# A change to a kernel

A Trainium2 kernel in raw Bass. Each change is traced through the code before it is run; then its result is given, and at the end why.

## The inputs

From the reference program:

~~~python
kernel_name = 'mk_seq_postln_d2_jaxref_r8_fa46b1'
~~~

The reference program's inputs, by name, type and shape:

~~~text
L0_attn_x: float32 [2, 2048, 256]
L0_attn_W_in: float32 [256, 1216]
L0_attn_W_out: float32 [512, 256]
L0_attn_dt_bias: float32 [64]
L0_attn_A_log: float32 [64]
L0_attn_D_param: float32 [64]
L0_attn_B_bias: float32 [64, 64]
L0_attn_C_bias: float32 [64, 64]
L0_attn_rope_freqs: float32 [64, 32]
L0_attn_norm_w: float32 [512]
L0_ffn_gate_w: float32 [256, 8]
L0_ffn_w1: float32 [8, 256, 224]
L0_ffn_w2: float32 [8, 224, 256]
L0_ffn_w3: float32 [8, 256, 224]
L0_ffn_sw1: float32 [256, 224]
L0_ffn_sw2: float32 [224, 256]
L0_ffn_sw3: float32 [256, 224]
L0_ffn_expert_bias: float32 [8]
L1_attn_ln_w: float32 [256]
L1_attn_ln_b: float32 [256]
L1_attn_W_in: float32 [256, 768]
L1_attn_b_in: float32 [768]
L1_attn_W_out: float32 [256, 256]
L1_attn_b_out: float32 [256]
L1_ffn_gate_w: int32 [1024, 256]
L1_ffn_gate_scale: float32 [1024]
L1_ffn_up_w: int32 [1024, 256]
L1_ffn_up_scale: float32 [1024]
L1_ffn_down_w: int32 [256, 1024]
L1_ffn_down_scale: float32 [256]
~~~

## The kernel

This version passes the check below. Parts that the changes do not touch are left out, as marked.

~~~python
import math
from contextlib import ExitStack
import concourse.bass as bass
from concourse import mybir
F32 = mybir.dt.float32
F32R = mybir.dt.float32r
BF16 = mybir.dt.bfloat16
ALU = mybir.AluOpType
ACT = mybir.ActivationFunctionType
BATCH, SEQ, DM = 2, 2048, 256
TOK = BATCH * SEQ
P = 128
KT = DM // P
L = 128
NC = SEQ // L
CT = BATCH * L
NH, HD, NS = 64, 8, 64
DI = NH * HD
NB = 4
HB = NH // NB
NG = HB // 2
NQ = HB // 4
QA = NH // 4
MAGIC = 12582912.0
# ... lines 25 to 27 left out
def at_least(e, sem, t, per, n, beside=None):
    v = t * per + n
    if isinstance(v, int) and v <= 0:
        return
    if beside is not None:
        e.wait_ge(beside, 1)
    e.wait_ge(sem, v)
def spread(ap, n):
    return bass.AP(tensor=ap.tensor, offset=ap.offset, ap=[list(z) for z in ap.ap] + [[0, n]])
def repeat(ap, n):
    pairs = [list(z) for z in ap.ap]
    return bass.AP(tensor=ap.tensor, offset=ap.offset, ap=[pairs[0], [0, n]] + pairs[1:])
def skew(ap, by):
    pairs = [list(z) for z in ap.ap]
    pairs[-2][0] += by
    return bass.AP(tensor=ap.tensor, offset=ap.offset, ap=pairs)
def on_all_partitions(ap):
    return bass.AP(tensor=ap.tensor, offset=ap.offset, ap=[[0, P]] + [list(z) for z in ap.ap])
def two_step_loop(e, body, steps, first=2, last=0):
    for t in range(first):
        body(t, t % 2)
    with e.Fori(first // 2, (steps - last) // 2) as j:
        body(j * 2, 0)
        body(j * 2 + 1, 1)
    for t in range(steps - last, steps):
        body(t, t % 2)
def project_and_decay(nc, held, I, W):
    with ExitStack() as ctx:
        def sb(name, shape, dt=F32):
            return ctx.enter_context(nc.sbuf_tensor("p0_" + name, shape, dt))
        def ps(name, n=512):
            return ctx.enter_context(nc.psum_tensor("p0_" + name, [P, n], F32))
# ... lines 60 to 62 left out
        S = {n: signal(nc, held, "p0_" + n) for n in names}
# ... lines 64 to 69 left out
        bias = sb("bias", [P, NH])
# ... lines 71 to 90 left out
        phi = sb("phi", [NH, CT])
# ... lines 92 to 96 left out
        pieces = sb("pieces", [NH, 2, 3, CT], BF16)
        negs = sb("negs", [NH, 2, 3, CT], BF16)
# ... lines 99 to 106 left out
        wu = sb("wu", [P, 2, BATCH, DI])
# ... lines 108 to 110 left out
        ph_ps = ps("ph_ps")
# ... lines 112 to 116 left out
        def _(e):
# ... lines 118 to 132 left out
            def store(t, p):
# ... lines 134 to 161 left out
            def step(t, p, more=True):
                store(t, p)
                if more:
                    load(t + 2, p)
# ... lines 166 to 181 left out
            def step(t, p):
                if not (isinstance(t, int) and t < 2):
                    at_least(e, stored[p], (t - p) , 8 * NST, 0)
                at_least(e, S["piece_ok"], t, 3, 3)
                e.tensor_tensor(negs[:, p, :, :], repeat(none[:, :], 3), pieces[:, p, :, :], ALU.subtract).then_inc(S["neg_ok"], 1)
                at_least(e, S["u_ok"], t, 2, 2)
                at_least(e, S["w_ok"], t, 1, 1)
                for b in range(BATCH):
                    e.tensor_tensor(wu[:, p, b, :].rearrange("p (h d) -> p h d", d=HD),
                                    u[:, p, b, :].rearrange("p (h d) -> p h d", d=HD),
                                    spread(w[:, b, :], HD), ALU.mult).then_inc(S["wu_ok"], 1)
# ... lines 193 to 271 left out
        def _(e):
            e.wait_ge(S["prep"], 7)
            e.tensor_scalar(nA_bc[:, :], nA_bc[:, :], -1.0, None, ALU.mult).then_inc(S["prep"], 1)
            e.tensor_scalar(nA_hm[:, :], nA_hm[:, :], -1.0, None, ALU.mult).then_inc(S["prep"], 1)
            e.wait_ge(S["prep"], 9)
            def step(t, p):
# ... lines 278 to 318 left out
                e.tensor_tensor(f1[:, :], phi[:, :], pp[:, p, 0, :], ALU.subtract).then_inc(S["f_ok"], 1)
# ... lines 320 to 327 left out
                for n in range(2):
                    e.tensor_tensor(expo[:, n, :, :], cum_ps[:, n * 2 * NH:(n + 1) * 2 * NH].rearrange("p (b h) -> p b h", b=BATCH),
                                    repeat(nA_bc[:, :], BATCH), ALU.mult).then_inc(S["sufA_ok"], 1)
                for b in range(BATCH):
                    at_least(e, S["xs_mm"], t, 2, b + 1)
                    at_least(e, S["dt_ok"], t, 1, 1)
                    e.tensor_tensor(u[:, p, b, :].rearrange("p (h d) -> p h d", d=HD),
                                    xs_ps[b][:, :].rearrange("p (h d) -> p h d", d=HD),
                                    spread(dt[:, b, :], HD), ALU.mult).then_inc(S["u_ok"], 1)
# ... lines 337 to 341 left out
            two_step_loop(e, step, NC)
def state_space_scan(nc, held, I, W):
    T = NB * NC
    with ExitStack() as ctx:
        def sb(name, shape, dt=F32):
# ... lines 347 to 359 stand in the diff
        mask4 = sb("mask4", [P, 4, P], BF16)
        ind = sb("ind", [15, 4])
        turn = sb("turn", [P, 1])
# ... lines 363 to 375 stand in the diff
        wu = sb("wu", [P, 2, BATCH, HB * HD])
        dec = sb("dec", [P, 2, NG * BATCH])
        et = sb("et", [P, 2, CT])
        uexp = sb("uexp", [P, 2, BATCH, HB, 32])
        mg = sb("mg", [P, 2, 512])
        rn = sb("rn", [P, 2, 4, 512])
        ab = sb("ab", [P, 4, 512])
        sn = sb("sn", [P, 2, NG, CT])
        cs = sb("cs", [P, 2, NG, CT])
        pc = sb("pc", [P, 2, 2, CT])
# ... lines 386 to 400 stand in the diff
        def _(e):
            e.dma_start(ident[:, :], I["c_ident"]).then_inc(S["const_in"], 16)
            e.dma_start(maskf[:, :], I["c_mask"]).then_inc(S["const_in"], 16)
            e.dma_start(ind[:, :], I["c_ind"]).then_inc(S["const_in"], 16)
            e.dma_start(turn[:, :], I["c_turn"]).then_inc(S["const_in"], 16)
# ... lines 406 to 479 stand in the diff
            e.memset(quart[:, :], math.pi / 2).then_inc(S["zeroed"], 1)
# ... lines 481 to 539 stand in the diff
                        for half in range(2):
                            m = e.matmul(sc_ps[half][:, (g * 2 + b) * L:(g * 2 + b + 1) * L],
                                         BR[half * 64:half * 64 + 64, 2 * q + g, b * L:(b + 1) * L],
# ... lines 543 to 616 stand in the diff
                e.activation(ab[:, n, :], rn[:, p, n, :], ACT.Abs).then_inc(S["abs_ok"], 1)
            def sines(t, p, n):
                at_least(e, S["prodB"], t, 2 * NG, -2 * NG)
                at_least(e, S["prodC"], t, 2 * NG, -2 * NG)
                e.activation(sn[:, p, 2 * n:2 * n + 2, :].rearrange("p g t -> p (g t)"), rn[:, p, n, :], ACT.Sin,
                             scale=turn[:, :]).then_inc(S["sin_ok"], 1)
# ... lines 623 to 638 stand in the diff
                        shifted(t + 2, q - 2)
                    if q < 3 and ahead:
# ... lines 641 to 649 stand in the diff
            for n in range(4):
                sines(0, 0, n)
# ... lines 652 to 664 stand in the diff
            for k in range(NB):
                e.wait_ge(freq_in[k], 16)
                e.tensor_copy(fa[:, 0, :], freq[:, k, :]).then_inc(S["fq"], 1)
                e.wait_ge(S["fq"], 5 * k + 1)
                e.scalar_tensor_tensor(out=freq[:, k, :], in0=fa[:, 0, :], scalar=less[:, 0:1], in1=freq[:, k, :],
                                       op0=ALU.mult, op1=ALU.add).then_inc(S["fq"], 1)
                e.wait_ge(S["fq"], 5 * k + 2)
                e.tensor_copy(fa[:, 1, :], freq[:, k, :]).then_inc(S["fq"], 1)
                e.wait_ge(S["fq"], 5 * k + 3)
# ... lines 674 to 680 stand in the diff
                          ).then_inc(S["prep"], 1)
# ... lines 682 to 722 stand in the diff
                at_least(e, dec_in[p], t - p, 16, 32)
                at_least(e, S["yi_mm"], t, U, U)
                e.tensor_tensor(yx[:, p, :], yx_ps, et[:, p, :], ALU.mult).then_inc(S["yx_ok"], 1)
                at_least(e, S["yx_ok"], t, 1, 1)
# ... lines 727 to 766 stand in the diff
def norm_tiles(sb, n=""):
    return dict(st=sb(f"ln{n}_st", [P, BATCH, 6]), mv=sb(f"ln{n}_mv", [P, BATCH, 2]), ve=sb(f"ln{n}_ve", [P, BATCH]),
                rs=sb(f"ln{n}_rs", [P, BATCH]), go=sb(f"ln{n}_go", [P, 1]))
def norm_vector(e, S, N, t, src, dst, free):
    at_least(e, S["ln_out"], t, 2, 0)
    for b in range(BATCH):
        e.bn_stats(N["st"][:, b, :], src[:, b, :]).then_inc(S["ln_stat"], 1)
# ... lines 774 to 781 left out
    for b in range(BATCH):
        e.tensor_scalar(dst[:, b, :], src[:, b, :], N["mv"][:, b, 0:1], N["rs"][:, b:b + 1], ALU.subtract, ALU.mult
# ... lines 784 to 787 left out
def tokens_of(ap, t):
    return ap[bass.ds(t, 1), :, :, :].rearrange("c b l d -> (c l) b d")
def turned_of(ap, t):
    return ap[bass.ds(t, 1), :, :, :].rearrange("c p k t -> (c p) k t")
# ... lines 792 to 794 left out
class Phase:
    def __init__(self, nc, ctx, held, prefix, names, pairs):
        self.nc, self.ctx, self.prefix = nc, ctx, prefix
        self.S = {n: signal(nc, held, f"{prefix}_{n}") for n in names.split()}
        for n in pairs.split():
            self.S[n] = [signal(nc, held, f"{prefix}_{n}{p}") for p in range(2)]
    def sb(self, name, shape, dt=F32):
        return self.ctx.enter_context(self.nc.sbuf_tensor(f"{self.prefix}_{name}", shape, dt))
    def ps(self, name):
        return self.ctx.enter_context(self.nc.psum_tensor(f"{self.prefix}_ps_{name}", [P, 512], F32))
def finish_mixer(nc, held, I, W):
    with ExitStack() as ctx:
        F = Phase(nc, ctx, held, "p2", "const_in prep fold xs_mm z_mm silu_ok mix_ok g_ok g2_ok o_mm ms_ok rms_ok xr_ok tr_mm xt_ok "
                  + " ".join(norm_names()), "x_in stored")
        S, sb, ps = F.S, F.sb, F.ps
# ... lines 810 to 832 left out
        def _(e):
# ... lines 834 to 850 left out
            def store(t, p):
                at_least(e, S["ln_out"], t, 2, 2)
                e.dma_start(tokens_of(W["x1"], t), x1[:, p, :, :]).then_inc(S["stored"][p], 16)
                at_least(e, S["xt_ok"], t, 1, 1)
                e.dma_start(turned_of(W["x1T"], t), x1T[:, p, :, :]).then_inc(S["stored"][p], 16)
# ... lines 856 to 863 left out
            def step(t, p):
                at_least(e, S["ms_ok"], t, 1, 1)
                e.tensor_tensor(rms[:, :], ms[:, :], mhalf[:, :], ALU.pow).then_inc(S["rms_ok"], 1)
                norm_pool(e, S, N, t, mhalf)
            two_step_loop(e, step, NC)
        @block.tensor
        def _(e):
# ... lines 871 to 873 left out
            def turn(t, p):
# ... lines 875 to 975 left out
def mixture_of_experts(nc, held, I, W):
    E, HID = 8, 224
    HH = HID // 2
    with ExitStack() as ctx:
        F = Phase(nc, ctx, held, "p3", "const_in prep gate_mm gmax_ok gexp_ok gsum_ok score_ok sb_ok top_ok topi_ok topf_ok eq_ok wt_ok "
                  "wtT_mm wtT_ok sbc_mm xin_ok a_mm b_mm silu_ok h_ok o_mm xr_ok tr_mm xt_ok " + " ".join(norm_names()), "x_in stored")
        S, sb, ps = F.S, F.sb, F.ps
# ... lines 983 to 988 left out
        row = sb("row", [E, E, P])
# ... lines 990 to 1009 left out
        g_ps = ps("g")
        s_ps = [ps(f"s{n}") for n in range(2)]
        a_ps, b_ps = [ps(f"a{n}") for n in range(2)], [ps(f"b{n}") for n in range(2)]
# ... lines 1013 to 1016 left out
        def _(e):
# ... lines 1018 to 1029 left out
            def store(t, p):
                at_least(e, S["ln_out"], t, 2, 2)
                e.dma_start(tokens_of(W["x2"], t), x2[:, p, :, :]).then_inc(S["stored"][p], 16)
# ... lines 1033 to 1059 left out
            def scores(t, x):
                at_least(e, S["wtT_ok"], t, 1, 1)
                at_least(e, S["xin_ok"], t, E, x - 2)
                e.matmul(s_ps[x % 2][:, 0:CT], row[:, x - 1, :], wtT[:, :], start=True, stop=True
                         ).then_inc(S["sbc_mm"], 1)
# ... lines 1065 to 1122 left out
            def step(t, p, last=False):
                for x in range(X):
                    at_least(e, S["a_mm"], t, X, x + 1)
                    at_least(e, S["h_ok"], t, X, x - 1)
                    i = (p + x) % 2
                    e.activation(sa[:, i, :, :].rearrange("p n t -> p (n t)"), a_ps[i][0:HH, :], ACT.Silu).then_inc(S["silu_ok"], 1)
                    if x == 3 and not last:
                        gate(t + 1)
                    if x == 7 and not last:
                        copy_scores(t + 1)
# ... lines 1133 to 1227 left out
def key_value_product(nc, held, I, W):
    with ExitStack() as ctx:
        F = Phase(nc, ctx, held, "p4", "const_in prep hn_tr hT_ok q_mm q_ok q_rot q_done k_mm v_mm kb_ok vb_ok k_rot kr_ok kk_ok kn_ok "
                  "kv_ok A_mm A_ok A_out " + " ".join(norm_names()), "x_in stored")
        S, sb, ps = F.S, F.sb, F.ps
# ... lines 1233 to 1251 left out
        kk = sb("kk", [P, DM])
# ... lines 1253 to 1279 left out
            def store(t, p):
                at_least(e, S["q_done"], t, 2, 2)
                e.dma_start(turned_of(W["q"], t), qo[:, p, :, :]).then_inc(S["stored"][p], 16)
# ... lines 1283 to 1293 left out
            def step(t, p, last=False):
                if not last:
                    norm_pool(e, S, N, t + 1, mhalf)
                at_least(e, S["kk_ok"], t, 2, 2)
                at_least(e, S["A_mm"], t, 1, 0)
                e.tensor_tensor(kni[:, :], kn[:, :], mhalf[:, :], ALU.pow).then_inc(S["kn_ok"], 1)
# ... lines 1300 to 1450 left out
def output_and_ffn(nc, held, I, W):
    HI = 1024
    NI = HI // P
    NU = NI // 2
    with ExitStack() as ctx:
        F = Phase(nc, ctx, held, "p5", "const_in prep deq WA_ok Y_mm s1_ok xr_ok tr_mm xt_ok xh_ok xl_ok g_mm u_mm silu_ok h_ok hh_ok hl_ok "
                  "o_mm xm_ok xs_ok kept "
                  + " ".join(norm_names()) + " " + " ".join("b" + n for n in norm_names()), "x_in stored")
        S, sb, ps = F.S, F.sb, F.ps
# ... lines 1460 to 1463 left out
        wg, wu, wd = sb("wg", [P, KT, HI]), sb("wu", [P, KT, HI]), sb("wd", [P, NI, DM])
        gs, us = sb("gs", [P, NI]), sb("us", [P, NI])
        ds = sb("ds", [P, DM])
# ... lines 1467 to 1489 left out
        g_ps, u_ps = [ps(f"g{n}") for n in range(2)], [ps(f"u{n}") for n in range(2)]
# ... lines 1491 to 1493 left out
        def _(e):
# ... lines 1495 to 1509 left out
            def store(t, p):
                at_least(e, S["bln_out"], t, 2, 2)
                e.dma_start(W["out"].rearrange("b (c l) d -> c b l d", l=L)[bass.ds(t, 1), :, :, :].rearrange("c b l d -> (c l) b d"),
                            x4[:, p, :, :]).then_inc(S["stored"][p], 16)
# ... lines 1514 to 1560 left out
        def _(e):
# ... lines 1562 to 1572 left out
            def turn(t, p):
# ... lines 1574 to 1604 left out
            def step(t, p, last=False):
                later = not (isinstance(t, int) and t == 0)
# ... lines 1607 to 1664 left out
        def _(e):
# ... lines 1666 to 1717 left out
            def step(t, p, last=False):
                later = not (isinstance(t, int) and t == 0)
# ... lines 1720 to 1723 left out
                if later:
# ... lines 1725 to 1729 left out
                if later:
# ... lines 1731 to 1735 left out
            with e.Fori(1, NC // 2 - 1) as j:
# ... lines 1737 to 1742 left out
def build(nc, I, out):
    def scratch(name, shape, dt=F32):
        return nc.dram_tensor("scratch_" + name, shape, dt, kind="Internal").ap()
    W = {"bc": scratch("bc", (NC, 192, CT)), "phi": scratch("phi", (NC, 3, NH, CT), BF16),
# ... lines 1747 to 1753 stand in the diff
    for phases in ((project_and_decay, state_space_scan), (finish_mixer, mixture_of_experts), (key_value_product, output_and_ffn)):
        held = []
        for phase in phases:
            phase(nc, held, I, W)
        nc.clear_and_free_semaphores(held)
        nc.all_engine_barrier()
def laid_out(x):
# ... lines 1761 to 1763 left out
    A["xT"] = np.ascontiguousarray(x["L0_attn_x"].reshape(TOK, DM).T)
# ... lines 1765 to 1772 left out
    A["A_hm"] = x["L0_attn_A_log"].reshape(QA, 4).T.reshape(NH, 1)
# ... lines 1774 to 1793 left out
    freq = np.zeros((NB, P, NG, P), f)
    less = np.zeros((P, 2), f)
    for n, (i, j) in enumerate(pairs):
        less[n * HB:(n + 1) * HB, 0] = -1.0 if j >= 1 else 0.0
        less[n * HB:(n + 1) * HB, 1] = -1.0 if j >= 2 else 0.0
        for h in range(NH):
            k, g, half = h // HB, h % HB // 2, h % 2
# ... lines 1801 to 1803 left out
    freq = freq.reshape(NB, P, NG * P)
    A["freq"] = freq
    beta = np.zeros((NB, P, 4, NG), f)
    for n, b in enumerate((x["L0_attn_B_bias"], x["L0_attn_C_bias"])):
        for h in range(NH):
            k, g, half = h // HB, h % HB // 2, h % 2
# ... lines 1810 to 1825 left out
    cols = np.concatenate([e, o, o, e, rest])
# ... lines 1827 to 1848 left out
    arrays, I = {}, {}
    for name, a in laid_out({k: _np.asarray(v) for k, v in inputs.items()}).items():
        arrays[f"in_{name}"] = a
        I[name] = nc.dram_tensor(f"in_{name}", a.shape, _mybir.dt.from_np(a.dtype), kind="ExternalInput").ap()
# ... lines 1853 to 1856 left out
~~~

## The check

Each version is built for the chip and then run in the instruction-level simulator with its race detector on. The run must end, and the outputs must be finite and agree with the reference within bounds. A version can fail by a data race, a semaphore race, a deadlock, NaN or inf, wrong values, a read of memory that it has not written, or a refusal by the build. The simulator fills memory that was never written with NaN and refuses most reads of bytes that still belong to an earlier tile.

## Change 1, to the kernel above

~~~diff
--- before.py
+++ after.py
@@ -347,13 +347,13 @@
             return ctx.enter_context(nc.sbuf_tensor("p1_" + name, shape, dt))
         def ps(name):
             return ctx.enter_context(nc.psum_tensor("p1_ps_" + name, [P, 512], F32))
-        names = ("const_in fq freq_out prep zeroed ph_mm mg_ok rn_ok abs_ok sin_ok cos_ok prodC rotC prodB rotB tr_mm bt_ok sc_mm g_mm d_ok "
-                 "m_ok yi_mm yx_mm ns_mm ustage st_dec st_ok yx_ok y_ok").split()
+        names = ("const_in beta_in bc_in bcp_ok fq prep zeroed ph_mm mg_ok rn_ok abs_ok sin_ok cos_ok prodC rotC prodB rotB tr_mm bt_ok "
+                 "sc_mm g_mm d_ok m_ok yi_mm yx_mm ns_mm ustage st_dec st_ok yx_ok y_ok").split()
         S = {n: signal(nc, held, "p1_" + n) for n in names}
         def sem2(n):
             return [signal(nc, held, f"p1_{n}{p}") for p in range(2)]
         freq_in = [signal(nc, held, f"p1_freq_in{k}") for k in range(NB)]
-        trig_in, rot_in, dec_in, y_out = sem2("trig_in"), sem2("rot_in"), sem2("dec_in"), sem2("y_out")
+        trig_in, rest_in, dec_in, y_out = sem2("trig_in"), sem2("rest_in"), sem2("dec_in"), sem2("y_out")
         ident = sb("ident", [P, P])
         identb = sb("identb", [P, P], BF16)
         maskf = sb("maskf", [P, P])
@@ -363,13 +363,11 @@
         quart = sb("quart", [P, 1])
         one = sb("one", [P, HD])
         phi = sb("phi", [P, 2, CT], BF16)
-        fp = sb("fp", [P, 2, NG * P], BF16)
-        freq = sb("freq", [P, NB, NG * P])
         fa = sb("fa", [P, 2, NG * P], BF16)
-        fo = sb("fo", [P, NB, NG * P], BF16)
+        fp = sb("fp", [P, NB, NG * P], BF16)
         less = sb("less", [P, 2])
-        beta = sb("beta", [P, 2, 4, NG])
-        bc = sb("bc", [P, 2, 4, CT])
+        beta = sb("beta", [P, NB, 4, NG])
+        bc = sb("bc", [P, 4, CT])
         GR = sb("GR", [15, 2, 4, NQ * CT], BF16)
         GL = sb("GL", [15, 2, NQ * CT], BF16)
         u_in = sb("u_in", [P, 2, BATCH, HB * HD])
@@ -386,15 +384,16 @@
         pb = sb("pb", [P, 2, 2, CT])
         CR = sb("CR", [P, NG, CT])
         BR = sb("BR", [P, NG, CT])
-        BT = sb("BT", [P, 2, 4, P])
+        BT = sb("BT", [P, NQ, 4, P])
         D = sb("D", [P, 4, 512])
-        M = sb("M", [P, 4, 512])
-        ST = sb("ST", [P, NQ, BATCH, 2, 32])
+        M = sb("M", [P, 2 * NQ, 512])
+        ST = sb("ST", [P, NB, NQ, BATCH, 2, 32])
         yx = sb("yx", [P, 2, CT])
         y = sb("y", [P, 2, CT])
-        ph_ps, bt_ps, y_ps, ns_ps = (ps(n) for n in ("ph", "bt", "y", "ns"))
+        freq = sn[:, :, :, :].rearrange("p a g t -> p (a g t)").rearrange("p (k n) -> p k n", k=NB)
+        c_ps, b_ps, turn_ps, y_ps, ns_ps, g_ps = (ps(n) for n in ("c", "b", "turn", "y", "ns", "g"))
         yi_ps, yx_ps = y_ps[:, 0:CT], y_ps[:, CT:2 * CT]
-        g_ps, sc_ps = ([ps(f"{n}{i}") for i in range(2)] for n in ("g", "sc"))
+        sc_ps = [ps(f"sc{i}") for i in range(2)]
         block = ctx.enter_context(nc.Block())
         U = NQ * BATCH
         @block.sync
@@ -406,74 +405,69 @@
             e.dma_start(less[:, :], I["c_less"]).then_inc(S["const_in"], 16)
             for k in range(NB):
                 e.dma_start(freq[:, k, :], I["freq"][k, :, :]).then_inc(freq_in[k], 16)
-            for k in range(NB):
-                e.wait_ge(S["fq"], 5 * k + 5)
-                e.dma_start(W["freq"][k, :, :], fo[:, k, :]).then_inc(S["freq_out"], 16)
-            e.wait_ge(S["freq_out"], 16 * NB)
+            e.dma_start(beta[:, :, :, :], I["beta"].rearrange("k p a g -> p k a g")).then_inc(S["beta_in"], 16)
             e.wait_ge(S["prep"], 5)
-            def store(t, p):
-                e.dma_start(W["y"][bass.ds(t, 1), :, :].rearrange("c r t -> (c r) t"), y[:, p, :]).then_inc(y_out[p], 16)
-            def load_trig(k, c, t, p):
+            def store(p, k, c):
+                e.dma_start(W["y"][bass.ds(c + k * NC, 1), :, :].rearrange("c r t -> (c r) t"), y[:, p, :]).then_inc(y_out[p], 16)
+            def load_bc(c):
+                at_least(e, S["bcp_ok"], c, 2, 0)
+                for n, row in ((1, 32), (0, 0), (2, 96), (3, 128)):
+                    for h in range(2):
+                        e.dma_start(bc[h * 64:(h + 1) * 64, n, :],
+                                    W["bc"][bass.ds(c, 1), row:row + 64, :].rearrange("c r t -> (c r) t")).then_inc(S["bc_in"], 16)
+            def load_trig(t, k, c):
+                p = k % 2
                 at_least(e, S["ph_mm"], t, 4, -4)
                 cc = bass.ds(c, 1)
                 for a, r in enumerate((3, 3, 2)):
-                    src = W["phi"].rearrange("c a (k h) t -> c a k h t", k=NB)[cc, a, :, :, :][:, bass.ds(k, 1), :, :]
-                    src = src.rearrange("c k h t -> (c k h) t")
+                    src = W["phi"].rearrange("c a (k h) t -> c a k h t", k=NB)[cc, a, k, :, :]
+                    src = src.rearrange("c h t -> (c h) t")
                     e.dma_start(phi[48 * a:48 * a + HB * r, p, :],
                                 bass.AP(tensor=src.tensor, offset=src.offset, ap=[[0, r]] + [list(z) for z in src.ap])
                                 ).then_inc(trig_in[p], 16)
-                e.dma_start(fp[:, p, :], W["freq"][bass.ds(k, 1), :, :].rearrange("k r m -> (k r) m")).then_inc(trig_in[p], 16)
-            def load_rest(k, c, t, p):
-                kk, cc = bass.ds(k, 1), bass.ds(c, 1)
-                at_least(e, S["rotB"], t, NG, -NG)
-                at_least(e, S["rotC"], t, NG, -NG)
-                for n, row in ((1, 32), (0, 0), (2, 96), (3, 128)):
-                    for h in range(2):
-                        e.dma_start(bc[h * 64:(h + 1) * 64, p, n, :],
-                                    W["bc"][cc, row:row + 64, :].rearrange("c r t -> (c r) t")).then_inc(rot_in[p], 16)
-                e.dma_start(beta[:, p, :, :], I["beta"][kk, :, :, :].rearrange("k p a g -> (k p) a g")).then_inc(rot_in[p], 16)
+            def load_rest(t, k, c):
+                p = k % 2
+                cc = bass.ds(c, 1)
                 at_least(e, S["g_mm"], t, U, -U, S["prep"])
                 for a in range(3):
                     e.dma_start(GR[a:a + 1, p, :, :],
-                                W["pieces"][cc, a, :, :].rearrange("c (h k q) t -> c k h (q t)", h=4, k=NB)[:, kk, :, :]
-                                .rearrange("c k h n -> (c k) h n")).then_inc(rot_in[p], 16)
+                                W["pieces"][cc, a, :, :].rearrange("c (h k q) t -> c k h (q t)", h=4, k=NB)[:, k, :, :]).then_inc(rest_in[p], 16)
                     e.dma_start(GL[3 + 4 * a:7 + 4 * a, p, :],
-                                W["negs"][cc, a, :, :].rearrange("c (h k q) t -> c k h (q t)", h=4, k=NB)[:, kk, :, :]
-                                .rearrange("c k h n -> (c k h) n")).then_inc(rot_in[p], 16)
+                                W["negs"][cc, a, :, :].rearrange("c (h k q) t -> c k h (q t)", h=4, k=NB)[:, k, :, :]
+                                .rearrange("c h n -> (c h) n")).then_inc(rest_in[p], 16)
                 at_least(e, S["ustage"], t, U, -U)
                 at_least(e, S["ns_mm"], t, NQ, -NQ)
-                e.dma_start(u_in[:, p, :, :], W["u"][cc, :, :, :].rearrange("c b l (k d) -> c k l b d", k=NB)[:, kk, :, :, :]
-                            .rearrange("c k l b d -> (c k l) b d")).then_inc(rot_in[p], 16)
-                e.dma_start(wu[:, p, :, :], W["wu"][cc, :, :, :].rearrange("c b l (k d) -> c k l b d", k=NB)[:, kk, :, :, :]
-                            .rearrange("c k l b d -> (c k l) b d")).then_inc(rot_in[p], 16)
-            def load_last(t, p):
+                e.dma_start(u_in[:, p, :, :], W["u"][cc, :, :, :].rearrange("c b l (k d) -> c k l b d", k=NB)[:, k, :, :, :]
+                            .rearrange("c l b d -> (c l) b d")).then_inc(rest_in[p], 16)
+                e.dma_start(wu[:, p, :, :], W["wu"][cc, :, :, :].rearrange("c b l (k d) -> c k l b d", k=NB)[:, k, :, :, :]
+                            .rearrange("c l b d -> (c l) b d")).then_inc(rest_in[p], 16)
+            def load_last(t, k, c):
+                p = k % 2
                 at_least(e, S["y_ok"], t, 1, -1)
                 if not (isinstance(t, int) and t < 2):
-                    store(t - 2, p)
-                tt = bass.ds(t, 1)
+                    store(p, (k + 2) % NB, c if k >= 2 else c - 1)
+                tt = bass.ds(c + k * NC, 1)
                 e.dma_start(dec[:, p, :], W["dec"][tt, :, :].rearrange("c p n -> (c p) n")).then_inc(dec_in[p], 16)
                 e.dma_start(et[:, p, :], W["et"][tt, :, :].rearrange("c p n -> (c p) n")).then_inc(dec_in[p], 16)
-            load_trig(0, 0, 0, 0)
-            load_rest(0, 0, 0, 0)
-            for c in range(1, 4):
-                load_trig(0, c, c, c % 2)
-                load_last(c - 1, (c - 1) % 2)
-                load_rest(0, c, c, c % 2)
-            with e.Fori(2, NC // 2) as j:
-                for p in range(2):
-                    load_trig(0, j * 2 + p, j * 2 + p, p)
-                    load_last(j * 2 + p - 1, 1 - p)
-                    load_rest(0, j * 2 + p, j * 2 + p, p)
-            with e.Fori(1, NB) as k:
-                with e.Fori(0, NC // 2) as j:
-                    for p in range(2):
-                        load_trig(k, j * 2 + p, k * NC + j * 2 + p, p)
-                        load_last(k * NC + j * 2 + p - 1, 1 - p)
-                        load_rest(k, j * 2 + p, k * NC + j * 2 + p, p)
-            load_last(T - 1, 1)
+            def step(t, k, c):
+                load_trig(t, k, c)
+                if not (isinstance(t, int) and t == 0):
+                    load_last(t - 1, (k + 3) % NB, c if k else c - 1)
+                load_rest(t, k, c)
+                if k == 0 and not (isinstance(c, int) and c == NC - 1):
+                    load_bc(c + 1)
+            load_bc(0)
+            for k in range(NB):
+                step(k, k, 0)
+            with e.Fori(1, NC - 1) as c:
+                for k in range(NB):
+                    step(c * NB + k, k, c)
+            for k in range(NB):
+                step(T - NB + k, k, NC - 1)
+            load_last(T - 1, NB - 1, NC - 1)
             for p in range(2):
                 at_least(e, S["y_ok"], T, 1, p - 1)
-                store(T - 2 + p, p)
+                store(p, NB - 2 + p, NC - 1)
                 e.wait_ge(y_out[p], 16 * T // 2)
         @block.gpsimd
         def _(e):
@@ -481,59 +475,73 @@
             e.memset(one[:, :], 1.0).then_inc(S["zeroed"], 1)
             e.memset(GL[:, :, :], 1.0).then_inc(S["prep"], 1)
             e.memset(uexp[:, :, :, :, :], 0.0).then_inc(S["zeroed"], 1)
-            e.memset(ST[:, :, :, :, :], 0.0).then_inc(S["zeroed"], 1)
+            e.memset(ST[:, :, :, :, :, :], 0.0).then_inc(S["zeroed"], 1)
             e.wait_ge(S["zeroed"], 4)
             def stage_u(t, p, q, b):
-                at_least(e, rot_in[p], t - p, 8 * 17, 16 * 17)
+                at_least(e, rest_in[p], t - p, 8 * 8, 16 * 8)
                 at_least(e, S["yi_mm"], t, U, -U)
                 e.tensor_tensor(skew(uexp[:, p, b, 4 * q:4 * q + 4, 0:HD], HD),
                                 u_in[:, p, b, q * 32:(q + 1) * 32].rearrange("p (h d) -> p h d", d=HD),
                                 repeat(one[:, :], 4), ALU.mult).then_inc(S["ustage"], 1)
-            def step(t, p):
+            def step(t, k, c):
+                p = k % 2
                 for g in range(NG):
                     at_least(e, S["prodC"], t, 2 * NG, 2 * g + 2)
-                    at_least(e, S["yx_mm"], t, U, g // 2 * 2 + 2 - U)
+                    at_least(e, S["yx_mm"], t, U, g // 4 * 4 + 4 - U)
                     at_least(e, S["sc_mm"], t, U, g // 2 * 2 + 2 - U)
                     e.tensor_tensor(CR[:, g, :], pc[:, g % 2, 0, :], pc[:, g % 2, 1, :], ALU.add).then_inc(S["rotC"], 1)
                     at_least(e, S["prodB"], t, 2 * NG, 2 * g + 2)
                     at_least(e, S["tr_mm"], t, NG, g + 1 - NG)
                     e.tensor_tensor(BR[:, g, :], pb[:, g % 2, 0, :], pb[:, g % 2, 1, :], ALU.add).then_inc(S["rotB"], 1)
                     stage_u(t, p, g // 2, g % 2)
-            two_step_loop(e, step, T)
+            for k in range(NB):
+                step(k, k, 0)
+            with e.Fori(1, NC - 1) as c:
+                for k in range(NB):
+                    step(c * NB + k, k, c)
+            for k in range(NB):
+                step(T - NB + k, k, NC - 1)
         @block.tensor
         def _(e):
             e.wait_ge(S["prep"], 5)
             e.wait_ge(S["zeroed"], 4)
             e.wait_ge(S["const_in"], 80)
-            def phases(t, p, n):
+            e.wait_ge(S["fq"], 5 * NB)
+            def phases(t, k, n):
+                p = k % 2
                 if n == 0:
-                    at_least(e, trig_in[p], t - p, 32, 64)
+                    at_least(e, trig_in[p], t - p, 24, 48)
                 at_least(e, S["rn_ok"], t, 4, n)
                 for g in range(2):
-                    m = e.matmul(ph_ps[:, g * CT:(g + 1) * CT], fp[:, p, (2 * n + g) * P:(2 * n + g + 1) * P], phi[:, p, :],
+                    m = e.matmul(turn_ps[:, g * CT:(g + 1) * CT], fp[:, k, (2 * n + g) * P:(2 * n + g + 1) * P], phi[:, p, :],
                                  start=True, stop=True)
                 m.then_inc(S["ph_mm"], 1)
             def turned(t, q):
+                if isinstance(t, int):
+                    e.wait_ge(S["rn_ok"], min(4 * t + q + 6, 4 * T))
+                else:
+                    at_least(e, S["rn_ok"], t, 4, q + 6)
+                at_least(e, S["bt_ok"], t, NQ, q)
                 for g in (2 * q, 2 * q + 1):
                     at_least(e, S["rotB"], t, NG, g + 1)
-                    at_least(e, S["bt_ok"], t, NQ, q)
                     for b in range(BATCH):
-                        m = e.transpose(bt_ps[:, (g % 2 * 2 + b) * P:(g % 2 * 2 + b + 1) * P],
+                        m = e.transpose(turn_ps[:, (g % 2 * 2 + b) * P:(g % 2 * 2 + b + 1) * P],
                                         BR[:, g, b * L:(b + 1) * L], ident[:, :])
                     m.then_inc(S["tr_mm"], 1)
-            def exponents(t, p, q, halves=(0, 1)):
-                for half in halves:
-                    n = 2 * q + half
-                    at_least(e, rot_in[p], t - p, 8 * 17, 16 * 17)
-                    at_least(e, S["d_ok"], t, U, n - 1)
-                    e.matmul(g_ps[half][:, :], identb[:, :], mask4[:, :, :].rearrange("p h l -> p (h l)"), start=True, stop=False)
-                    for b in range(BATCH):
-                        cols = slice(q * CT + b * L, q * CT + b * L + L)
-                        m = e.matmul(g_ps[half][:, :].rearrange("p (g b l) -> p g b l", g=2, b=BATCH)[:, :, b, :], GL[:, p, cols],
-                                     GR[:, p, half:4:2, cols], start=False, stop=(b == 1))
-                    m.then_inc(S["g_mm"], 1)
+            def exponents(t, p, q, half):
+                n = 2 * q + half
+                if n == 0:
+                    at_least(e, rest_in[p], t - p, 8 * 8, 16 * 8)
+                at_least(e, S["d_ok"], t, U, n)
+                e.matmul(g_ps[:, :], identb[:, :], mask4[:, :, :].rearrange("p h l -> p (h l)"), start=True, stop=False)
+                for b in range(BATCH):
+                    cols = slice(q * CT + b * L, q * CT + b * L + L)
+                    m = e.matmul(g_ps[:, :].rearrange("p (g b l) -> p g b l", g=2, b=BATCH)[:, :, b, :], GL[:, p, cols],
+                                 GR[:, p, half:4:2, cols], start=False, stop=(b == 1))
+                m.then_inc(S["g_mm"], 1)
             def scores(t, q):
                 at_least(e, S["rotC"], t, NG, 2 * q + 2)
+                at_least(e, S["rotB"], t, NG, 2 * q + 2)
                 at_least(e, S["m_ok"], t, U, 2 * q)
                 for g in range(2):
                     for b in range(BATCH):
@@ -543,74 +551,100 @@
                                          CR[half * 64:half * 64 + 64, 2 * q + g, b * L:(b + 1) * L], start=True, stop=True)
                             if g and b:
                                 m.then_inc(S["sc_mm"], 1)
-            def of_state(t, q, b, g):
-                if q == 0 and b == 0 and g == 0:
-                    at_least(e, S["st_ok"], t, 2, 0)
-                    at_least(e, S["y_ok"], t, 1, 0)
-                m = e.matmul(yx_ps[32 * q:32 * q + 32, b * L:(b + 1) * L], ST[:, q, b, g, :],
+            def of_state(k, q, b, g):
+                m = e.matmul(yx_ps[32 * q:32 * q + 32, b * L:(b + 1) * L], ST[:, k, q, b, g, :],
                              CR[:, 2 * q + g, b * L:(b + 1) * L], start=(g == 0), stop=(g == 1))
                 if g:
                     m.then_inc(S["yx_mm"], 1)
+            def of_chunk(p, q, b, h):
+                m = e.matmul(yi_ps[32 * q:32 * q + 32, b * L:(b + 1) * L], uexp[:, p, b, 4 * q + h, :],
+                             M[:, 2 * q + h % 2, (h // 2 * 2 + b) * L:(h // 2 * 2 + b + 1) * L], start=(h == 0), stop=(h == 3))
+                if h == 3:
+                    m.then_inc(S["yi_mm"], 1)
             def new_state(t, p, q):
+                at_least(e, S["bt_ok"], t, NQ, q + 1)
                 if q == 0:
                     at_least(e, S["st_ok"], t, 2, 0)
-                at_least(e, S["bt_ok"], t, NQ, q + 1)
                 for g in range(2):
                     for b in range(BATCH):
-                        m = e.matmul(ns_ps[:, ((q * 2 + b) * 2 + g) * 16:((q * 2 + b) * 2 + g) * 16 + 16], BT[:, q % 2, g * 2 + b, :],
+                        m = e.matmul(ns_ps[:, ((q * 2 + b) * 2 + g) * 16:((q * 2 + b) * 2 + g) * 16 + 16], BT[:, q, g * 2 + b, :],
                                      wu[:, p, b, (2 * q + g) * 16:(2 * q + g) * 16 + 16], start=True, stop=True)
                 m.then_inc(S["ns_mm"], 1)
-            def of_chunk(t, p, q, b, h):
-                if h == 0:
-                    at_least(e, S["ustage"], t, U, 2 * q + b + 1)
-                    at_least(e, S["m_ok"], t, U, 2 * q + 2)
-                m = e.matmul(yi_ps[32 * q:32 * q + 32, b * L:(b + 1) * L], uexp[:, p, b, 4 * q + h, :],
-                             M[:, 2 * (q % 2) + h % 2, (h // 2 * 2 + b) * L:(h // 2 * 2 + b + 1) * L], start=(h == 0), stop=(h == 3))
-                if h == 3:
-                    m.then_inc(S["yi_mm"], 1)
-            def outputs(state, chunk):
+            def first_outputs(t, p, k):
+                at_least(e, S["ustage"], t, U, 4)
+                at_least(e, S["m_ok"], t, U, 4)
                 for b in range(BATCH):
                     for h in range(4):
-                        if chunk:
-                            of_chunk(*chunk, b, h)
-                        if state and h % 2:
-                            of_state(*state, b, h // 2)
-            def step(t, p, ahead=2):
+                        for i in range(2):
+                            of_chunk(p, i, b, h)
+                        if h % 2:
+                            for i in range(2):
+                                of_state(k, 2 + i, b, h // 2)
+            def last_outputs(t, p):
+                at_least(e, S["ustage"], t, U, U)
+                at_least(e, S["m_ok"], t, U, U)
+                for b in range(BATCH):
+                    for h in range(4):
+                        for i in range(2):
+                            of_chunk(p, 2 + i, b, h)
+            def state_outputs(t, k):
+                at_least(e, S["y_ok"], t, 1, 0)
+                at_least(e, S["st_ok"], t, 2, -2 * NB + 2)
+                for b in range(BATCH):
+                    for g in range(2):
+                        for i in range(2):
+                            of_state(k, i, b, g)
+            def step(t, k, c, ahead=2):
+                p = k % 2
+                later = not (isinstance(t, int) and t == 0)
                 for q in range(NQ):
-                    before = (t, p, q - 1) if q else (None if isinstance(t, int) and t == 0 else (t - 1, 1 - p, NQ - 1))
+                    exponents(t, p, q, 0)
                     turned(t, q)
-                    exponents(t, p, q)
+                    exponents(t, p, q, 1)
+                    scores(t, q)
+                    at_least(e, S["bt_ok"], t, NQ, q + 1)
                     if q < 2 and ahead:
-                        phases(t + 1, 1 - p, q + 2)
+                        phases(t + 1, (k + 1) % NB, q + 2)
                     elif q >= 2 and ahead == 2:
-                        phases(t + 2, p, q - 2)
-                    scores(t, q)
-                    outputs((t, q) if q else None, before)
-                    if q == 1:
-                        outputs((t, 0), None)
+                        phases(t + 2, (k + 2) % NB, q - 2)
+                    if q == 0 and later:
+                        new_state(t - 1, 1 - p, NQ - 1)
+                    if q == 1 and later:
+                        last_outputs(t - 1, 1 - p)
+                    if q == 2:
                         new_state(t, p, 0)
-                    if q:
-                        new_state(t, p, q)
+                        new_state(t, p, 1)
+                        state_outputs(t, k)
+                    if q == 3:
+                        new_state(t, p, 2)
+                        first_outputs(t, p, k)
             for n in range(4):
                 phases(0, 0, n)
             for n in range(2):
                 phases(1, 1, n)
-            step(0, 0)
-            step(1, 1)
-            with e.Fori(1, T // 2 - 1) as j:
-                step(j * 2, 0)
-                step(j * 2 + 1, 1)
-            step(T - 2, 0, 1)
-            step(T - 1, 1, 0)
-            outputs(None, (T - 1, 1, NQ - 1))
+            for k in range(NB):
+                step(k, k, 0)
+            with e.Fori(1, NC - 1) as c:
+                for k in range(NB):
+                    step(c * NB + k, k, c)
+            for k in range(NB):
+                step(T - NB + k, k, NC - 1, min(2, NB - 1 - k))
+            new_state(T - 1, 1, NQ - 1)
+            last_outputs(T - 1, 1)
         @block.scalar
         def _(e):
             e.wait_ge(S["zeroed"], 4)
             e.wait_ge(S["const_in"], 80)
+            def held_bc(c):
+                at_least(e, S["bc_in"], c, 128, 128)
+                at_least(e, S["prodC"], c, 2 * NG * NB, 0)
+                e.activation(c_ps[:, :], bc[:, 2:4, :].rearrange("p a t -> p (a t)"), ACT.Copy).then_inc(S["bcp_ok"], 1)
+                at_least(e, S["prodB"], c, 2 * NG * NB, 0)
+                e.activation(b_ps[:, :], bc[:, 0:2, :].rearrange("p a t -> p (a t)"), ACT.Copy).then_inc(S["bcp_ok"], 1)
             def shifted(t, n):
                 at_least(e, S["ph_mm"], t, 4, n + 1)
                 at_least(e, S["rn_ok"], t, 4, n - 1)
-                e.activation(mg[:, n % 2, :], ph_ps[:, :], ACT.Copy, bias=MAGIC).then_inc(S["mg_ok"], 1)
+                e.activation(mg[:, n % 2, :], turn_ps[:, :], ACT.Copy, bias=MAGIC).then_inc(S["mg_ok"], 1)
             def magnitude(t, p, n):
                 at_least(e, S["rn_ok"], t, 4, n + 1)
                 at_least(e, S["cos_ok"], t, 4, n - 3)
@@ -623,16 +657,18 @@
                 at_least(e, S["abs_ok"], t, 4, n + 1)
                 e.activation(cs[:, p, 2 * n:2 * n + 2, :].rearrange("p g t -> p (g t)"), ab[:, n, :], ACT.Sin,
                              bias=quart[:, :], scale=-TWO_PI).then_inc(S["cos_ok"], 1)
-            def step(t, p, ahead=2):
+            def decays(t, n):
+                at_least(e, S["g_mm"], t, U, n + 1)
+                at_least(e, S["m_ok"], t, U, n - 3)
+                e.activation(D[:, n % 4, :], g_ps[:, :], ACT.Exp).then_inc(S["d_ok"], 1)
+            def step(t, k, c, ahead=2):
+                p = k % 2
                 for q in range(NQ):
-                    for b in range(BATCH):
-                        n = 2 * q + b
-                        at_least(e, S["g_mm"], t, U, n + 1)
-                        at_least(e, S["m_ok"], t, U, n - 3)
-                        e.activation(D[:, n % 4, :], g_ps[b][:, :], ACT.Exp).then_inc(S["d_ok"], 1)
+                    decays(t, 2 * q)
                     at_least(e, S["tr_mm"], t, NG, 2 * q + 2)
-                    at_least(e, S["ns_mm"], t, NQ, q - 1)
-                    e.activation(BT[:, q % 2, :, :].rearrange("p a n -> p (a n)"), bt_ps[:, :], ACT.Copy).then_inc(S["bt_ok"], 1)
+                    at_least(e, S["ns_mm"], t, NQ, q - 3)
+                    e.activation(BT[:, q, :, :].rearrange("p a n -> p (a n)"), turn_ps[:, :], ACT.Copy).then_inc(S["bt_ok"], 1)
+                    decays(t, 2 * q + 1)
                     if q < 2 and ahead:
                         shifted(t + 1, q + 2)
                     elif q >= 2 and ahead == 2:
@@ -641,9 +677,12 @@
                         magnitude(t + 1, 1 - p, q + 1)
                     elif q == 3 and ahead == 2:
                         magnitude(t + 2, p, 0)
+                    if k == NB - 1 and q == 2 and not (isinstance(c, int) and c == NC - 1):
+                        held_bc(c + 1)
                     if q % 2 and ahead:
                         for n in (q - 1, q):
                             sines(t + 1, 1 - p, n)
+            held_bc(0)
             for n in range(4):
                 shifted(0, n)
                 magnitude(0, 0, n)
@@ -652,13 +691,13 @@
             shifted(1, 0)
             magnitude(1, 1, 0)
             shifted(1, 1)
-            step(0, 0)
-            step(1, 1)
-            with e.Fori(1, T // 2 - 1) as j:
-                step(j * 2, 0)
-                step(j * 2 + 1, 1)
-            step(T - 2, 0, 1)
-            step(T - 1, 1, 0)
+            for k in range(NB):
+                step(k, k, 0)
+            with e.Fori(1, NC - 1) as c:
+                for k in range(NB):
+                    step(c * NB + k, k, c)
+            for k in range(NB):
+                step(T - NB + k, k, NC - 1, min(2, NB - 1 - k))
         @block.vector
         def _(e):
             e.wait_ge(S["const_in"], 80)
@@ -674,7 +713,7 @@
                 e.scalar_tensor_tensor(out=freq[:, k, :], in0=fa[:, 1, :], scalar=less[:, 1:2], in1=freq[:, k, :],
                                        op0=ALU.mult, op1=ALU.add).then_inc(S["fq"], 1)
                 e.wait_ge(S["fq"], 5 * k + 4)
-                e.tensor_copy(fo[:, k, :], freq[:, k, :]).then_inc(S["fq"], 1)
+                e.tensor_copy(fp[:, k, :], freq[:, k, :]).then_inc(S["fq"], 1)
             e.tensor_copy(GR[:, :, :, :].rearrange("p a h n -> p (a h) n")[:, 0:4, :], spread(ind[:, :], NQ * CT)
                           ).then_inc(S["prep"], 1)
             e.tensor_copy(GR[:, :, :, :].rearrange("p a h n -> p (a h) n")[:, 4:8, :], spread(ind[:, :], NQ * CT)
@@ -682,41 +721,47 @@
             e.tensor_copy(mask4[:, :, :], repeat(maskf[:, :], 4)).then_inc(S["prep"], 1)
             e.tensor_copy(identb[:, :], ident[:, :]).then_inc(S["prep"], 1)
             e.wait_ge(S["zeroed"], 4)
+            e.wait_ge(S["beta_in"], 16)
             def trig(t, p, n):
                 at_least(e, S["mg_ok"], t, 4, n + 1)
                 at_least(e, S["abs_ok"], t, 4, n - 7)
                 at_least(e, S["sin_ok"], t, 4, n - 7)
-                e.scalar_tensor_tensor(out=rn[:, p, n, :], in0=mg[:, n % 2, :], scalar=MAGIC, in1=ph_ps[:, :],
+                e.scalar_tensor_tensor(out=rn[:, p, n, :], in0=mg[:, n % 2, :], scalar=MAGIC, in1=turn_ps[:, :],
                                        op0=ALU.subtract, op1=ALU.subtract).then_inc(S["rn_ok"], 1)
-            def products(t, p, g):
-                at_least(e, S["cos_ok"], t, 4, g // 2 + 1)
-                at_least(e, S["sin_ok"], t, 4, g // 2 + 1)
-                at_least(e, rot_in[p], t - p, 8 * 17, 16 * 17)
+            def products(t, k, c, g):
+                p = k % 2
+                if g % 2 == 0:
+                    at_least(e, S["cos_ok"], t, 4, g // 2 + 1)
+                    at_least(e, S["sin_ok"], t, 4, g // 2 + 1)
+                if k == 0 and g == 0:
+                    at_least(e, S["bcp_ok"], c, 2, 1)
                 at_least(e, S["rotC"], t, NG, g - 1)
                 for n, tr in ((2, cs), (3, sn)):
-                    e.scalar_tensor_tensor(out=pc[:, g % 2, n - 2, :], in0=bc[:, p, n, :], scalar=beta[:, p, n, g:g + 1],
+                    e.scalar_tensor_tensor(out=pc[:, g % 2, n - 2, :], in0=c_ps[:, (n - 2) * CT:(n - 1) * CT], scalar=beta[:, k, n, g:g + 1],
                                            in1=tr[:, p, g, :], op0=ALU.add, op1=ALU.mult).then_inc(S["prodC"], 1)
+                if k == 0 and g == 0:
+                    at_least(e, S["bcp_ok"], c, 2, 2)
                 at_least(e, S["rotB"], t, NG, g - 1)
                 for n, tr in ((0, cs), (1, sn)):
-                    e.scalar_tensor_tensor(out=pb[:, g % 2, n, :], in0=bc[:, p, n, :], scalar=beta[:, p, n, g:g + 1],
+                    e.scalar_tensor_tensor(out=pb[:, g % 2, n, :], in0=b_ps[:, n * CT:(n + 1) * CT], scalar=beta[:, k, n, g:g + 1],
                                            in1=tr[:, p, g, :], op0=ALU.add, op1=ALU.mult).then_inc(S["prodB"], 1)
             def decayed(t, n):
                 at_least(e, S["sc_mm"], t, U, n + 1)
                 at_least(e, S["d_ok"], t, U, n + 1)
-                at_least(e, S["yi_mm"], t, U, n // 2 * 2 - 2)
-                e.tensor_tensor(M[:, n % 4, :], sc_ps[n % 2][:, :], D[:, n % 4, :], ALU.mult).then_inc(S["m_ok"], 1)
-            def new_state(t, p):
+                at_least(e, S["yi_mm"], t, U, n // 4 * 4 + 4 - U)
+                e.tensor_tensor(M[:, n, :], sc_ps[n % 2][:, :], D[:, n % 4, :], ALU.mult).then_inc(S["m_ok"], 1)
+            def new_state(t, p, k):
                 at_least(e, dec_in[p], t - p, 16, 32)
                 at_least(e, S["yx_mm"], t, U, U)
                 for h in range(2):
                     r = slice(h * 64, h * 64 + 64)
-                    e.tensor_tensor(state_blocks(r, h), state_blocks(r, h),
+                    e.tensor_tensor(state_blocks(k, r, h), state_blocks(k, r, h),
                                     spread(dec[r, p, :].rearrange("p (n e) -> p n e", e=2), HD), ALU.mult).then_inc(S["st_dec"], 1)
                 at_least(e, S["ns_mm"], t, NQ, NQ)
                 at_least(e, S["st_dec"], t, 2, 2)
                 for h in range(2):
                     r = slice(h * 64, h * 64 + 64)
-                    e.tensor_tensor(state_blocks(r, h), state_blocks(r, h),
+                    e.tensor_tensor(state_blocks(k, r, h), state_blocks(k, r, h),
                                     ns_ps[r, 0:NQ * BATCH * 32].rearrange("p (n e d) -> p n e d", e=2, d=16)[:, :, :, h * HD:(h + 1) * HD],
                                     ALU.add).then_inc(S["st_ok"], 1)
             def outputs(t, p):
@@ -727,40 +772,41 @@
                 if not (isinstance(t, int) and t < 2):
                     at_least(e, y_out[p], t - p, 8, 0)
                 e.tensor_tensor(y[:, p, :], yi_ps, yx[:, p, :], ALU.add).then_inc(S["y_ok"], 1)
-            def state_blocks(r, h):
-                return skew(ST[r, :, :, :, h * HD:(h + 1) * HD].rearrange("p q b e d -> p (q b) e d"), 16)
-            def step(t, p, ahead=2):
+            def state_blocks(k, r, h):
+                return skew(ST[r, k, :, :, :, h * HD:(h + 1) * HD].rearrange("p q b e d -> p (q b) e d"), 16)
+            def step(t, k, c, ahead=2):
+                p = k % 2
                 later = not (isinstance(t, int) and t == 0)
                 for q in range(NQ):
-                    products(t, p, 2 * q)
-                    products(t, p, 2 * q + 1)
+                    products(t, k, c, 2 * q)
+                    if q < 3 and ahead:
+                        trig(t + 1, 1 - p, q + 1)
+                    elif q == 3 and ahead == 2:
+                        trig(t + 2, p, 0)
+                    products(t, k, c, 2 * q + 1)
+                    if q == 2 and later:
+                        outputs(t - 1, 1 - p)
                     if q:
-                        if q == 1 and later:
-                            outputs(t - 1, 1 - p)
                         decayed(t, 2 * q - 2)
                         decayed(t, 2 * q - 1)
                     elif later:
                         decayed(t - 1, 2 * NQ - 2)
                         decayed(t - 1, 2 * NQ - 1)
-                    if q < 3 and ahead:
-                        trig(t + 1, 1 - p, q + 1)
-                    elif q == 3 and ahead == 2:
-                        trig(t + 2, p, 0)
-                    if q == 0 and later:
-                        new_state(t - 1, 1 - p)
+                    if q == 1 and later:
+                        new_state(t - 1, 1 - p, (k + 3) % NB)
             for n in range(4):
                 trig(0, 0, n)
             trig(1, 1, 0)
-            step(0, 0)
-            step(1, 1)
-            with e.Fori(1, T // 2 - 1) as j:
-                step(j * 2, 0)
-                step(j * 2 + 1, 1)
-            step(T - 2, 0, 1)
-            step(T - 1, 1, 0)
+            for k in range(NB):
+                step(k, k, 0)
+            with e.Fori(1, NC - 1) as c:
+                for k in range(NB):
+                    step(c * NB + k, k, c)
+            for k in range(NB):
+                step(T - NB + k, k, NC - 1, min(2, NB - 1 - k))
             decayed(T - 1, 2 * NQ - 2)
             decayed(T - 1, 2 * NQ - 1)
-            new_state(T - 1, 1)
+            new_state(T - 1, 1, NB - 1)
             outputs(T - 1, 1)
 def norm_names():
     return "ln_stat ln_mv ln_var ln_rs ln_out".split()
@@ -1747,7 +1793,7 @@
          "pieces": scratch("pieces", (NC, 3, NH, CT), BF16), "negs": scratch("negs", (NC, 3, NH, CT), BF16),
          "dec": scratch("dec", (NB * NC, P, NG * BATCH)), "et": scratch("et", (NB * NC, P, CT)),
          "u": scratch("u", (NC, BATCH, L, DI)), "wu": scratch("wu", (NC, BATCH, L, DI)),
-         "freq": scratch("freq", (NB, P, NG * P), BF16), "y": scratch("y", (NB * NC, P, CT)),
+         "y": scratch("y", (NB * NC, P, CT)),
          "x1": scratch("x1", (NC, BATCH, L, DM)), "x1T": scratch("x1T", (NC, P, KT, CT)),
          "x2": scratch("x2", (NC, BATCH, L, DM)), "q": scratch("q", (NC, P, KT, CT)), "A": scratch("A", (P, KT * BATCH)),
          "out": out}
~~~

### Trace

1. The diff, in order.
 - Semaphores: `beta_in`, `bc_in`, `bcp_ok` are added, `freq_out` goes, `rot_in` becomes `rest_in`.
 - Tiles: `fp` holds all four k, `fo` goes, `freq` becomes a view of `sn`, `beta` covers NB, `bc` has one copy; `BT`, `M`, `ST` grow.
 - PSUM: `c_ps, b_ps, turn_ps, y_ps, ns_ps, g_ps` and two `sc_ps`.
 - Sync: the order becomes c outer, k inner, t = 4c + k; `load_bc` is new.
 - Pool: the yx wait and `rest_in` count change, with the new loop order.
 - Tensor: `turned`, `exponents`, `scores` and the output functions are re-timed; phases and transposes share `turn_ps`.
 - Scalar: `held_bc` copies `bc` into PSUM; `decays` is split around the BT copy.
 - Vector: `products` reads `c_ps`/`b_ps`; `decayed`, `new_state`, `outputs` move.
 - `build`: scratch `freq` goes.

2. Space. Per partition: `M` +8 KiB, `ST` +6, `BT` +4, `fp` +4; `freq` −16, `fo` −8, `bc` −4, `beta` +0.25. The total shrinks by nearly 6 KiB. PSUM: six named tiles plus two `sc_ps` make eight 2 KiB banks, which the Trainium skill's PSUM page allows per partition.

3. Is `freq` on top of `sn` safe? `sn` holds 2·8·256 = 4096 floats, `freq` 4·8·128 = 4096. The first `sines(0, 0, n)` follows `shifted(0, n)` on the scalar queue, which waits for `ph_mm`. The tensor engine gives that only after `e.wait_ge(S["fq"], 5 * NB)`, so every reduction has left `freq`. Closed by that wait.

4. Counts of the double-buffered loads. `trig_in`: three DMAs, 48 per load; the wait at t = 1 is 48, at t = 5 it is 4·24 + 48 = 144, so loads 1, 3 and 5 must all have landed. `rest_in`: 3 + 3 + 1 + 1 = 8 DMAs, 128 per load, and 64(t − p) + 128 fits. `load_rest(t)` waits for g_mm ≥ 8t − 8, ustage ≥ 8t − 8, ns_mm ≥ 4t − 4, each meaning work through t − 2 is done, so its slot is free. `beta` is covered by the vector's `beta_in` wait of 16.

5. Store indices. At step t = 4 (k = 0, c = 1) the call is `load_last(3, 3, 0)`, which stores k = 1, c = 0, that is t = 1. At t = 5 it is `load_last(4, 0, 1)`, storing k = 2, c = 0, that is t = 2. The tail stores t = 61, then 62 and 63. Each parity gets 32 stores, equal to the final `16 * T // 2`.

6. PSUM sharing. Could transposes hit `turn_ps` while the vector reads phases? `turned(0, 0)` waits for rn_ok ≥ 6, which is `trig(1, 1, 1)`, the last phase issued before it; `phases` after it follows the bt_ok wait. In `y_ps`, `first_outputs` puts chunk products in quadrants 0 and 1 and state products in 2 and 3, so one start flag does not clear the other's open group, since the skill's PSUM page clears bits per bank and quadrant. `state_outputs` waits for y_ok ≥ t. `ST[:, k]` is covered by st_ok ≥ 2t − 6, the updates through t − 4.

7. `held_bc` and `load_bc`, values by hand. Each `held_bc` adds 2 to `bcp_ok`. `load_bc(c)` waits for 2c. `load_bc(0)` has no wait. `load_bc(1)`, at sync step 0, needs 2, which `held_bc(0)` at the scalar's start supplies once bc_in reaches 128. `load_bc(2)`, at the end of sync step 4 (k = 0, c = 1), needs 4, which only `held_bc(1)` gives. `held_bc(1)` is called by the scalar at `k == NB - 1 and q == 2` of step 3.

8. Can the scalar reach `held_bc(1)` while sync is parked at `load_bc(2)`? In scalar step 3, q = 2, with ahead = 2, the line `shifted(t + 2, q - 2)` comes before `held_bc(c + 1)`. It is `shifted(5, 0)`, waiting for ph_mm ≥ 4·5 + 1 = 21. Twenty counts cover t = 0 to 4, so the 21st is `phases(5, 1, 0)`.

9. Who raises ph_mm to 21? The tensor engine in step 3, q = 2: `phases(t + 2, (k + 2) % NB, q - 2)`, that is `phases(5, 1, 0)`. With n = 0 it waits for trig_in[1] ≥ 144 by step 4's count. The third load into parity 1 is `load_trig(5, 1, 1)`, issued at the start of sync step 5.

10. Does sync issue that load before parking? Sync step 4 runs `load_trig(4)`, `load_last(3)`, `load_rest(4)`, then `if k == 0 and ...: load_bc(c + 1)`. `load_trig(5)` is next on the same queue. No other engine issues that load. The `at_least` at the head of `load_bc` is an ordinary wait, and the sync block executes it in its written order.

11. The ring is closed: sync at `load_bc(2)` waits for bcp_ok 4; that needs `held_bc(1)`, behind the scalar's `shifted(5, 0)`; that needs `phases(5, 1, 0)`; that needs `load_trig(5)`, behind `load_bc(2)`. Could an earlier increment of `bcp_ok` reach 4? Only `held_bc` increments it, and `held_bc(0)` gives 2. Could trig_in[1] reach 144 otherwise? Only loads 1 and 3 precede, giving 96. No timing breaks the ring.

12. Does anything stop sooner? Steps 0 to 2 need phases up to t = 4, whose `load_trig(4)` waits for ph_mm ≥ 12 (through t = 2), before the `load_bc(2)` in step 4. In `held_bc`, `prodC` ≥ 64 needs products of step 3 at q = 3, and the vector's `trig(5, 1, 0)` between them needs only the mg_ok from the shift ahead of `held_bc`; that wait alone would close.

13. Weighing: sizes, indices, bank sharing and slot counts hold where printed. The ring of step 11 is met on every schedule, near step 3, before any last-chunk output. The forecast is that sync, tensor and scalar stand still for ever, with vector and Pool starving behind them.

Verdict before the run: it deadlocks (chance of passing: 4 in 100).

### Result

The version deadlocked.

~~~text
DeadlockException: Deadlock detected!
simulate(): machine quiescent with 5 timeline(s) still parked — deadlock:
  Core 0: ACT waits for PE, PE waits for SP, SP waits for ACT.
  The program has branches, so an instruction said to be still to come may never run.
  Core 0: ACT is stuck at I-5461 (EventSemaphore, just before kernel.py:647): p1_ph_mm (Sem146) is 20 and must be >= 21. PE I-3230 (Matmult, kernel.py:516) would add 1, but comes 2 instructions after I-3228, where PE is stuck; 27 more instructions would add to it.
  Core 0: PE is stuck at I-3228 (EventSemaphore, just before kernel.py:516): p1_trig_in1 (Sem175) is 96 and must be >= 144. SP I-1130 (DMACopy, kernel.py:425) would add 16, but comes 14 instructions after I-13983, where SP is stuck; 11 more instructions would add to it.
  Core 0: SP is stuck at I-13983 (FusedRegOps, just before kernel.py:416): p1_bcp_ok (Sem142) is 2 and must be >= 4. ACT I-5468 (Activation, kernel.py:641) would add 1, but comes 5 instructions after I-5461, where ACT is stuck; 3 more instructions would add to it.
  Core 0: DVE is stuck at I-6784 (EventSemaphore, just before kernel.py:729): p1_mg_ok (Sem147) is 20 and must be >= 21. ACT I-5462 (Activation, kernel.py:647) would add 1, but comes 1 instruction after I-5461, where ACT is stuck; 27 more instructions would add to it.
  Core 0: PL is stuck at I-1701 (EventSemaphore, just before kernel.py:492): p1_prodC (Sem152) is 62 and must be >= 64. DVE I-6787 (TensorScalarPtr, kernel.py:740) would add 1, but comes 2 instructions after I-6784, where DVE is stuck; 129 more instructions would add to it.
~~~

## Trying a fix

Step 11 of the trace already names this ring: ACT lacks `p1_ph_mm` 21, PE lacks `p1_trig_in1` 144, and SP lacks `p1_bcp_ok` 4 at `load_bc(2)`. The `k == 0` guard puts that wait ahead of `load_trig(5, 1, 1)`; it must come after it.

~~~diff
--- before.py
+++ after.py
@@ -455,5 +455,5 @@
                     load_last(t - 1, (k + 3) % NB, c if k else c - 1)
                 load_rest(t, k, c)
-                if k == 0 and not (isinstance(c, int) and c == NC - 1):
+                if k == 1 and not (isinstance(c, int) and c == NC - 1):
                     load_bc(c + 1)
             load_bc(0)
~~~

`load_bc(c + 1)` now follows `load_trig(4c + 1)`, so `held_bc(c)` can run first. Its batch is still loaded in sync step 4c + 1, before `held_bc(c + 1)` in scalar step 4c + 3. `load_rest(4c + 1)` needs ns_mm 16c, given in tensor step 4c at q = 0, which no later load holds up. Counts and space stay the same. What remains is a fault that the early stop hid, such as a race in the re-timed waits. Chance of passing: 87 in 100.

The patched version passed the check.

The run confirms that calling `load_bc(c + 1)` after `load_trig(4c + 1)` opens the ring; it does not test the patched version on a chip. The patch cures the fault and keeps the `bcp_ok` wait. Only `load_bc(1)` gives up a lead of one step that it could use: for c of 1 and more, the release that `load_bc(c + 1)` waits for cannot come before `load_trig(4c + 1)` has landed. Right after `load_trig(t, k, c)` in the `k == 1` step is another place the code allows; no run tried it.

## Why change 1 failed

The rule comes from the code: each queue runs in written order, so a parked wait also holds back every load written behind it. `load_bc(c)` waits `at_least(e, S["bcp_ok"], c, 2, 0)`. Before the change the `bc` loads stood in `load_rest`, behind `load_trig` of the same step, and waited for `rotB` and `rotC` of 8t − 8, work through step t − 2.

A chip would hang too (not run): the waits form a cycle in the code, and the Trainium skill's page on debugging hangs names unsatisfiable semaphore waits as a cause.

The trace in hindsight. The forecast was right, and steps 7 to 11 decided it. One false detail, step 12: "needs only the mg_ok". `trig(5, 1, 0)` also waits for `abs_ok` and `sin_ok` of 4·5 − 7 = 13. `sin_ok` is already 18 once scalar step 3 has passed q = 1, so `mg_ok` alone is missing, as the message shows. The result settles the doubt whether an earlier increment could free sync: none came. The `freq` closure of step 3 lies before the stop, since `ph_mm` had reached 20. The `turn_ps` and `y_ps` closures of step 6 were not exercised to the end by this run; the patched version leaves those lines alone and passed in the simulator.

To carry over. When a load that waits on a consumer's release is placed in an in-order load queue, list the loads queued behind it and check whether that consumer, through the instructions ahead of its release on its own queue, needs one of them first.
